# A change to a kernel

A Trainium2 kernel in raw Bass. Each change is traced through the code before it is run; then its result is given, and at the end why.

## The inputs

From the reference program:

~~~python
kernel_name = 'mk_early_fusion_d2_tok_img512_r4_9637b3'
~~~

The reference program's inputs, by name, type and shape:

~~~text
x: float32 [128, 64, 64, 3]
txt: float32 [128, 32, 128]
L0_tok_conv_w: float32 [16, 16, 15, 128]
L0_tok_conv_b: float32 [128]
L0_tok_gamma: float32 [128]
L0_tok_beta: float32 [128]
L0_tok_dense_w: float32 [128, 128]
L0_tok_dense_b: float32 [128]
L0_attn_W_in: float32 [256, 128]
L0_attn_W_x: float32 [120, 128]
L0_attn_W_dt: float32 [128, 24]
L0_attn_b_dt: float32 [128]
L0_attn_A_log: float32 [128, 48]
L0_attn_D_param: float32 [128]
L0_attn_W_out: float32 [128, 128]
L0_attn_gamma: float32 [128]
L0_attn_beta: float32 [128]
L0_ffn_router_w: float32 [128, 8]
L0_ffn_w1: float32 [8, 128, 512]
L0_ffn_b1: float32 [8, 512]
L0_ffn_w2: float32 [8, 512, 128]
L0_ffn_b2: float32 [8, 128]
L0_ffn_gamma: float32 [8, 128]
L0_ffn_beta: float32 [8, 128]
L1_attn_Wq: float32 [128, 128]
L1_attn_bq: float32 [128]
L1_attn_Wk: float32 [128, 128]
L1_attn_bk: float32 [128]
L1_attn_Wv: float32 [128, 128]
L1_attn_bv: float32 [128]
L1_attn_W1: float32 [128, 128]
L1_attn_b1: float32 [128]
L1_attn_W2: float32 [128, 128]
L1_attn_b2: float32 [128]
L1_ffn_W1: float32 [8, 128, 256]
L1_ffn_b1: float32 [8, 256]
L1_ffn_W2: float32 [8, 256, 128]
L1_ffn_b2: float32 [8, 128]
L1_ffn_Wg: float32 [128, 8]
L1_ffn_bg: float32 [8]
~~~

## The kernel

This version passes the check below. Parts that the changes do not touch are left out, as marked.

~~~python
from contextlib import ExitStack
import numpy as np
import concourse.bass as bass
# ... lines 4 to 9 stand in the diff
P = 128
B, L, D = 128, 48, 128
IMG_T, TXT_T = 16, 32
T = B * L
TILES = T // P
NG = T // 512
GT = 4
AG = T // 384
NS, DTR = 48, 24
E0, F0 = 8, 512
E1, F1 = 8, 256
KC = 9
KR = 108
TOPK = int(3 * np.log(L))
BIG = 3.0e38
# ... lines 25 to 30 stand in the diff
    out = {"ident": np.eye(P)}
    def rows(n):
        re = [(k, 0) for k in range(n // 2 + 1)]
        return re + [(k, 1) for k in range(1, n // 2)]
    def forward(n, pos, swap):
        m = np.zeros((len(pos), n))
        for r, (k, im) in enumerate(rows(n)):
            if swap and k in (0, n // 2):
                continue
            a = 2 * np.pi * k * pos / n
            m[:, r] = -np.sin(a) if im != swap else np.cos(a)
# ... lines 42 to 59 left out
    hold = np.zeros((L, 2 * L - 1))
# ... lines 61 to 81 left out
CONSTS = constants()
def after(eng, semaphore, n):
    eng.wait_ge(semaphore, n + HEAD)
class Own:
    def __init__(self, eng, semaphore, per_turn=0, spare=None):
        self.spare = spare
        self.eng, self.semaphore, self.per_turn, self.turn, self.n = eng, semaphore, per_turn, 0, 0
    def begin(self, turn):
        self.turn, self.n = turn, 0
    def done(self, ins):
        self.n += 1
        ins.then_inc(self.semaphore, 1)
    def wait(self):
        after(self.eng, self.semaphore, self.turn * self.per_turn + self.n)
    def link(self, ins):
        self.done(ins)
        self.wait()
    def hold(self):
        self.wait()
        self.eng.sem_inc(self.spare, 1)
    def end(self):
        assert self.n == self.per_turn, self.n
def build(nc, a, consts, out):
    root = ExitStack()
    def opener(ctx):
        def sb(name, shape, dt=F32):
# ... lines 108 to 114 stand in the diff
    def row_bcast(ap, n=P):
        return ap.partition_broadcast(n)
    with root:
        sb = opener(root)
        bank = [root.enter_context(nc.psum_tensor(f"bank{i}", [P, 512], F32)) for i in range(8)]
        cst = sb("cst", [P, CONSTS.shape[1]])
        def con(name):
            at, r, c = CONST_COLS[name]
# ... lines 123 to 130 stand in the diff
        moe(nc, a, locals(), first=False)
def front(nc, a, consts, g):
    bank, cst, ident, h_tok = g["bank"], g["cst"], g["ident"], g["h_tok"]
    opener, semaphores, head_start, row_bcast = g["opener"], g["semaphores"], g["head_start"], g["row_bcast"]
    with ExitStack() as ctx:
        sb = opener(ctx)
        h0T = sb("h0T", [P, T])
        w_inT = sb("w_inT", [P, 256])
        w_xT = sb("w_xT", [P, DTR + 2 * NS])
        w_dtT = sb("w_dtT", [DTR, P])
        w_outT = sb("w_outT", [P, P])
        ones_mean = sb("ones_mean", [P, P])
        ones = sb("ones", [P, P])
        embed(nc, a, consts, g, locals())
        gT = sb("gT", [P, T])
        selective_scan(nc, a, g, locals())
        scan_residual(nc, a, g, locals())
def embed(nc, a, consts, g, f):
# ... lines 149 to 155 stand in the diff
        img = [sb(f"img{i}", [P, 18, 198]) for i in range(2)]
        wsh = [sb(f"wsh{i}", [KR, KC, D]) for i in range(5)]
        wc = wsh[0]
        patch = sb("patch", [P, 4, 18 * 54])
        xT = sb("xT", [KR, KC, 4, P])
        txt = sb("txt", [P, 32, D])
        w_in = sb("w_in", [P, 2, P])
        w_x = sb("w_x", [DTR + 2 * NS, P])
        w_dt = sb("w_dt", [P, DTR])
        w_out = sb("w_out", [P, P])
        dense = sb("dense", [P, P])
        cols = sb("cols", [P, 4])
        cb = sb("cb", [P, D])
# ... lines 169 to 174 left out
        rs = sb("rs", [P, 4])
        mhalf = sb("mhalf", [P, 4])
        (s_img0, s_img1, s_w, s_wz, s_zero, s_txt, s_wsum, s_tr, s_ev, s_conv, s_y, s_var, s_rs, s_yn, s_ynT, s_ynTc,
         s_dense, s_h0, s_tt, s_tc, s_wt, s_wtc, s_dve, s_small, s_pl, s_cst, s_patch) = g["semaphores"](
# ... lines 179 to 186 left out
        def dense_of(pe, t):
            pe.wait_ge(s_yn, t + 1)
            for j in range(4):
                mm = pe.transpose(bank[4][:, j * P:(j + 1) * P], yn[:, j, :], ident)
            mm.then_inc(s_ynT, 1)
# ... lines 192 to 196 left out
        with nc.Block() as block:
            @block.sync
            def _(sp):
                sp.dma_start(cst[:], consts).then_inc(s_cst, 16)
                def load_image(t):
                    im = img[t % 2]
                    landed = (s_img0, s_img1)[t % 2]
                    if t >= 2:
                        sp.wait_ge(s_patch, 4 * (t - 1))
                    sp.dma_start(im[:, 1:17, 3:195], x_rows[P * t:P * (t + 1)]).then_inc(landed, 16)
                    for i in range(3):
                        src = x_img[32 * t:32 * (t + 1)]
                        sp.dma_start(im[i + 1::4, 0, 3:195], src[:, i, 15]).then_inc(landed, 16)
                        sp.dma_start(im[i::4, 17, 3:195], src[:, i + 1, 0]).then_inc(landed, 16)
                sp.wait_ge(s_zero, 2)
# ... lines 212 to 218 left out
            def _(act):
                for dst, src in ((w_in[:], a["L0_attn_W_in"].rearrange("(h e) d -> e h d", h=2)),
# ... lines 221 to 226 left out
                    act.dma_start(dst, src).then_inc(s_small, 16)
                act.wait_ge(s_small, 16 * 9)
                for n, (dst, src) in enumerate(((w_inT[:], bank[6][:, 0:256]), (w_xT[:], bank[6][:, 256:376]),
                                                (w_dtT[:], bank[7][0:DTR, 0:P]), (w_outT[:], bank[7][:, P:2 * P]))):
                    act.wait_ge(s_wt, 1)
                    nc.scalar.activation(dst, src, ACT.Copy).then_inc(s_wtc, 1)
                for q in range(8):
                    act.wait_ge(s_tt, q + 1)
                    nc.scalar.activation(
                        h0T[:].rearrange("p (b t) -> p b t", t=L)[:, 16 * q:16 * (q + 1), IMG_T:L],
                        bank[6 + q % 2][:].rearrange("p (b t) -> p b t", t=TXT_T), ACT.Copy).then_inc(s_tc, 1)
                for t in range(IT):
                    for k in range(KC):
                        act.wait_ge(s_tr, KC * t + k + 1)
                        if t >= 1 and k == 0:
                            act.wait_ge(s_conv, t)
                        nc.scalar.activation(xT[:, k], bank[(KC * t + k) % 2][0:KR].rearrange("p (j q) -> p j q", j=4),
                                             ACT.Copy).then_inc(s_ev, 1)
# ... lines 245 to 251 left out
            def _(pool):
# ... lines 253 to 255 left out
                for s, (du, dv) in enumerate(shifts):
                    for ul in range(2):
                        first = (ul - du) % 2
# ... lines 259 to 274 left out
            def _(pe):
# ... lines 276 to 283 left out
                for q in range(8):
# ... lines 285 to 288 left out
                    for c in range(4):
                        mm = pe.transpose(bank[6 + q % 2][:, c * P:(c + 1) * P], txt[:, 4 * q + c, :], ident)
                    mm.then_inc(s_tt, 1)
                for t in range(IT):
                    pe.wait_ge(s_patch, 4 * (t + 1))
                    for k in range(KC):
# ... lines 295 to 297 left out
                        for j in range(4):
                            mm = pe.transpose(bank[n % 2][0:KR, j * P:(j + 1) * P],
# ... lines 300 to 308 left out
                    for j in range(4):
                        for k in range(KC):
                            mm = pe.matmul(bank[3][:, j * P:(j + 1) * P], xT[:, k, j, :], wc[:, k, :],
# ... lines 312 to 315 left out
            def _(dve):
# ... lines 317 to 319 left out
                def link(ins):
                    own[0] += 1
                    ins.then_inc(s_dve, 1)
                    dve.wait_ge(s_dve, own[0])
# ... lines 324 to 372 left out
def selective_scan(nc, a, g, f):
    bank, cst, ident = g["bank"], g["cst"], g["ident"]
# ... lines 375 to 377 left out
    N = 384
    with ExitStack() as ctx:
        sb = g["opener"](ctx)
        xc, sq, ve, rs, xl = (sb(n, [P, N]) for n in ("xc", "sq", "sve", "srs", "sxl"))
# ... lines 382 to 389 left out
        mhalf = sb("mhalf2", [P, N])
# ... lines 391 to 397 left out
        dec, hh, acc, seg = (sb(n, [P, N]) for n in ("dec", "hh", "acc", "seg"))
        s_sw, s_a, s_scan, s_gen, s_gz, s_wt2, s_gb, s_gm = g["semaphores"](
            ctx, "s_sw", "s_a", "s_scan", "s_gen", "s_gz", "s_wt2", "s_gb", "s_gm")
# ... lines 401 to 408 left out
            def after(self, name):
                if self.head or self.names.index(name):
                    self.wait(name)
# ... lines 412 to 489 left out
        with nc.Block() as block:
# ... lines 491 to 526 left out
            def _(pe):
# ... lines 528 to 532 left out
                for j in range(2):
                    mm = pe.matmul(bank[1][:, j * P:(j + 1) * P], ones[0:NS, :], prod[:, j, :],
# ... lines 535 to 537 left out
                for n in range(NS // 4):
                    if n >= 4:
                        pe.wait_ge(s_gm, n - 3)
                    for j in range(4):
                        k = 4 * n + j
                        mm = pe.matmul(bank[4 + n % 4][:, j * P:(j + 1) * P],
# ... lines 544 to 661 left out
def scan_residual(nc, a, g, f):
    bank, cst, ident, h_tok = g["bank"], g["cst"], g["ident"], g["h_tok"]
    h0T, gT, w_outT = f["h0T"], f["gT"], f["w_outT"]
    with ExitStack() as ctx:
        sb = g["opener"](ctx)
        S = [P, GT, D]
# ... lines 668 to 670 left out
        xl = [sb(f"xl{k}", S) for k in range(2)]
# ... lines 672 to 674 left out
        rs = sb("rrs", [P, 2, GT])
        eps, mhalf = sb("reps", [P, GT]), sb("rmhalf", [P, GT])
        gam, bet = sb("rgam", [P, D]), sb("rbet", [P, D])
        sems = g["semaphores"](ctx, "r_stage", "r_tr", "r_y", "r_h", "r_var", "r_rs", "r_done", "r_own", "r_pool")
        s_stage, s_tr, s_y, s_h, s_var, s_rs, s_done, s_own, s_pool = sems
        s_p, s_c, s_spare = g["semaphores"](ctx, "r_params", "r_consts", "r_spare")
        with nc.Block() as block:
# ... lines 682 to 686 left out
            def _(pool):
                g["head_start"](pool, sems)
# ... lines 689 to 692 left out
                with pool.Fori(0, NG // 2) as i:
                    for k in range(2):
                        t = 2 * i + k
                        own.begin(t)
                        for r in range(2):
                            after(pool, s_var, 2 * t + r + 1)
                            own.link(nc.gpsimd.tensor_tensor(rs[:, r], mv[:, r, :, 1], eps[:], ALU.add))
                            nc.gpsimd.tensor_tensor(rs[:, r], rs[:, r], mhalf[:], ALU.pow).then_inc(s_rs, 1)
                        own.end()
            @block.scalar
            def _(act):
                with act.Fori(0, NG // 2) as i:
                    for k in range(2):
# ... lines 706 to 708 left out
                        act.sem_inc(s_spare, 1)
                        nc.scalar.activation(hs[k][:], h0T[:, bass.ds(t * 512, 512)], ACT.Copy)
                        nc.scalar.activation(gs[k][:], gT[:, bass.ds(t * 512, 512)], ACT.Copy).then_inc(s_stage, 1)
# ... lines 712 to 716 left out
            def _(pe):
                with pe.Fori(0, NG // 2) as i:
                    for k in range(2):
# ... lines 720 to 723 left out
                        for j in range(GT):
                            mm = pe.transpose(bank[k][:, j * P:(j + 1) * P], hs[k][:, j * P:(j + 1) * P], ident)
                        mm.then_inc(s_tr, 1)
                        for j in range(GT):
                            mm = pe.matmul(bank[2 + k][:, j * P:(j + 1) * P], gs[k][:, j * P:(j + 1) * P],
                                           w_outT[:], start=True, stop=True)
                        mm.then_inc(s_y, 1)
            @block.vector
            def _(dve):
                V = nc.vector
                own = Own(dve, s_own, 13, s_spare)
                def stats(x, r):
# ... lines 736 to 741 left out
                    i.then_inc(s_var, 1)
# ... lines 743 to 747 left out
                dve.wait_ge(s_p, 32)
                with dve.Fori(0, NG // 2) as i:
                    for k in range(2):
# ... lines 751 to 760 left out
                        dve.sem_inc(s_spare, 1)
# ... lines 762 to 773 left out
                        V.tensor_tensor(h_tok[:, bass.ds(t * GT, GT), :], xl[k][:], ht[k][:], ALU.add
                                        ).then_inc(s_done, 1)
                        own.end()
def moe(nc, a, g, first):
    bank, cst, ident, h_tok, out = g["bank"], g["cst"], g["ident"], g["h_tok"], g["out"]
    E, F, name = (E0, F0, "L0_ffn") if first else (E1, F1, "L1_ffn")
    FC = F // P
    pre = "m0_" if first else "m1_"
    out_g = out.rearrange("b t d -> (b t) d").rearrange("(c p) d -> p c d", p=P)
    with ExitStack() as ctx:
        sb0 = g["opener"](ctx)
        def sb(n, shape, dt=F32):
            return sb0(pre + n, shape, dt)
# ... lines 787 to 801 stand in the diff
        ex, wm = sb("ex", [P, GT, E]), sb("wm", [P, GT, E])
        den = sb("den", [P, GT, 1])
# ... lines 804 to 823 stand in the diff
                turn(2 * i + 1, 1, i, True)
            turn(NG - 2, 0, NG // 2 - 1, True)
            turn(NG - 1, 1, NG // 2 - 1, False)
        def tiles(ap):
            return ap.rearrange("p (j d) -> p j d", j=GT)
        with nc.Block() as block:
            @block.sync
            def _(sp):
                W1, B1, W2, B2 = (a[f"{name}_{n}"] for n in (("w1", "b1", "w2", "b2") if first
                                                             else ("W1", "b1", "W2", "b2")))
# ... lines 834 to 844 stand in the diff
                if not first:
                    with sp.Fori(0, NG // 2) as i:
                        for k in range(2):
                            t = 2 * i + k
                            after(sp, s_done, t + 1)
                            sp.dma_start(out_g[:, bass.ds(t * GT, GT), :], og[k][:]).then_inc(written[k], 16)
                    sp.wait_ge(s_o0, HEAD + 16 * (NG // 2))
# ... lines 852 to 902 stand in the diff
                            n = (t * E + e) * FC + c
# ... lines 904 to 921 stand in the diff
                copy_wT(0, 0)
                turns(act, turn)
            @block.tensor
            def _(pe):
# ... lines 926 to 946 stand in the diff
                    after(pe, s_done, t)
                    for j in range(GT):
                        mm = pe.matmul(bank[7][:, j * P:(j + 1) * P], wT[k][:, j * P:(j + 1) * P],
                                       bet[:] if first else b2[:], start=True, stop=True)
# ... lines 951 to 970 stand in the diff
                        hidden(t, k, e)
                        if e == 1:
# ... lines 973 to 997 stand in the diff
                    after(dve, s_done, t - 1)
                    own.link(V.tensor_scalar(hg[k][:], h_tok[:, bass.ds(t * GT, GT), :], 1.0, None, ALU.mult))
                    for j in range(GT):
                        i = V.bn_stats(st[:, j], hg[k][:, j])
                    own.done(i)
                    own.hold()
                    for j in range(GT):
                        i = V.bn_aggr(mv[:, j], st[:, j])
                    i.then_inc(s_var, 1)
                    after(dve, s_rs, t + 1)
                    after(dve, s_tr, t - 1)
                    for j in range(GT):
# ... lines 1010 to 1024 stand in the diff
                        i = V.max(m8[:, j], lgx[k][:, j])
                    own.link(i)
                    n = 2 if first else 1
                    own.done(V.tensor_copy(rl[:, :, 0:n], m8[:, :, 0:n]))
                    if first:
                        V.tensor_tensor(ex[:], lgx[k][:, :, 0:E], m8[:, :, 0:1].broadcast_to([P, GT, E]),
                                        ALU.subtract).then_inc(s_exin, 1)
                    own.hold()
                    for j in range(GT):
                        i = V.match_replace(rep[:, j], rl[:, j], lgx[k][:, j], BIG)
                    own.link(i)
                    if first:
                        after(dve, s_ex, t + 1)
                        own.link(V.scalar_tensor_tensor(wm[:], rep[:, :, 0:E], BIG, ex[:], ALU.is_equal, ALU.mult))
                        own.link(V.tensor_reduce(den[:, :, 0], wm[:], AX.X, ALU.add))
                        own.link(V.reciprocal(den[:], den[:]))
# ... lines 1041 to 1075 stand in the diff
                    for j in range(GT):
                        if e == 0:
                            i = V.tensor_scalar(acc[:, j], y[:, j], wg[k][:, j, e:e + 1], None, ALU.mult)
                        else:
                            i = V.scalar_tensor_tensor(acc[:, j], y[:, j], wg[k][:, j, e:e + 1], acc[:, j],
                                                       ALU.mult, ALU.add)
                    i.then_inc(s_yfree, 1)
                    after(dve, s_yfree, n + 1)
                def turn(t, k, pair, ahead):
                    exp_own.begin(t)
# ... lines 1086 to 1101 stand in the diff
                    if first:
                        V.tensor_tensor(h_tok[:, bass.ds(t * GT, GT), :], acc[:], hg[k][:], ALU.add
                                        ).then_inc(s_done, 1)
                    else:
                        after(dve, written[k], pair * 16)
# ... lines 1107 to 1112 stand in the diff
    bank, cst, con, ident, h_tok = g["bank"], g["cst"], g["con"], g["ident"], g["h_tok"]
    NT, NP, L2, W = 3, 4, 2 * L, 384
    with ExitStack() as ctx:
        sb0 = g["opener"](ctx)
        def sb(n, shape, dt=F32):
            return sb0("a_" + n, shape, dt)
        wqkv = sb("wqkv", [P, 4, D])
        bqkv = sb("bqkv", [L2, 4, D])
        w1, w2 = sb("w1", [P, D]), sb("w2", [P, D])
        b1, b2 = sb("b1", [P, 1]), sb("b2", [L2, D])
        hg = [sb(f"hg{k}", [P, NT, D]) for k in range(2)]
        xn = [sb(f"xn{k}", [P, NT, D]) for k in range(2)]
# ... lines 1125 to 1140 left out
        ve, rs = sb("ve", [P, NT]), sb("rs", [P, NT])
        eps, mhalf = sb("eps", [P, NT]), sb("mhalf", [P, NT])
        names = ("var pn rs xn tr xnT qkvb qkv qf kfb kf pq sf ps corr corrc exin ex wl wtr wlT wf wfc vf pv zf pz xsb xs "
                 "r1b r1 yb y ob o ot done den own").split()
        sems = g["semaphores"](ctx, *["a_" + n for n in names])
        (s_var, s_pn, s_rs, s_xn, s_tr, s_xnT, s_qkvb, s_qkv, s_qf, s_kfb, s_kf, s_pq, s_sf, s_ps, s_corr, s_corrc,
         s_exin, s_ex, s_wl, s_wtr, s_wlT, s_wf, s_wfc, s_vf, s_pv, s_zf, s_pz, s_xsb, s_xs, s_r1b, s_r1, s_yb, s_y,
         s_ob, s_o, s_ot, s_done, s_den, s_own) = sems
        s_p, s_c, s_spare = g["semaphores"](ctx, "a_params", "a_consts", "a_spare")
        n_loads = 11
# ... lines 1151 to 1160 left out
        def flat(ap):
            return ap.rearrange("p j d -> p (j d)")
        def pairs(ap):
            return ap.rearrange("p (j d) -> p j d", j=NP)
        with nc.Block() as block:
            @block.sync
            def _(sp):
                for j, n in enumerate("qkv"):
                    sp.dma_start(wqkv[:, j], a[f"L1_attn_W{n}"]).then_inc(s_p, 16)
                    sp.dma_start(bqkv[:, j], a[f"L1_attn_b{n}"].partition_broadcast(L2)).then_inc(s_p, 16)
                sp.dma_start(w1[:], a["L1_attn_W1"]).then_inc(s_p, 16)
                sp.dma_start(w2[:], a["L1_attn_W2"]).then_inc(s_p, 16)
                sp.dma_start(b1[:], a["L1_attn_b1"].rearrange("(d o) -> d o", o=1)).then_inc(s_p, 16)
                sp.dma_start(b2[:], a["L1_attn_b2"].partition_broadcast(L2)).then_inc(s_p, 16)
                sp.dma_start(wqkv[:, 3], g["consts"][:, 0:P]).then_inc(s_p, 16)
            @block.gpsimd
            def _(pool):
                g["head_start"](pool, sems)
                nc.gpsimd.memset(eps[:], 1e-5).then_inc(s_c, 1)
                nc.gpsimd.memset(mhalf[:], -0.5).then_inc(s_c, 1)
                nc.gpsimd.memset(rl[:], -BIG).then_inc(s_c, 1)
                nc.gpsimd.memset(bqkv[:, 3], 0.0).then_inc(s_c, 1)
                pool.wait_ge(s_c, 4)
                def norm(t, k):
                    after(pool, s_var, t + 1)
                    nc.gpsimd.tensor_tensor(ve[:], mv[:, :, 1], eps[:], ALU.add).then_inc(s_pn, 1)
                    after(pool, s_pn, t + 1)
                    nc.gpsimd.tensor_tensor(rs[:], ve[:], mhalf[:], ALU.pow).then_inc(s_rs, 1)
                turns(pool, norm, lambda t, k: None)
            @block.scalar
            def _(act):
                act.wait_ge(s_p, 16 * n_loads)
                A = nc.scalar.activation
                def first_half(t, k):
                    after(act, s_tr, t + 1)
                    A(xnT[k][:], bank[0][:, 0:W], ACT.Copy).then_inc(s_xnT, 1)
                    after(act, s_kfb, t + 1)
                    after(act, s_ps, t)
                    A(flat(kf[:]), bank[0][0:L2, :], ACT.Copy).then_inc(s_kf, 1)
                    after(act, s_corr, t + 1)
                    A(corr[k][:].rearrange("p b t -> p (b t)"), bank[2][:, 0:W], ACT.Copy).then_inc(s_corrc, 1)
                    after(act, s_exin, t + 1)
                    A(ew[:], ew[:], ACT.Exp).then_inc(s_ex, 1)
                def second_half(t, k):
                    after(act, s_wtr, t + 1)
                    A(flat(wlT[k][:]), bank[4][0:L2, :], ACT.Copy).then_inc(s_wlT, 1)
# ... lines 1207 to 1220 left out
            def _(pe):
# ... lines 1222 to 1224 left out
                def first_half(t, k):
                    after(pe, s_xn, t + 1)
                    after(pe, s_kf, t)
                    for j in range(NT):
                        mm = pe.transpose(bank[0][:, j * P:(j + 1) * P], xn[k][:, j], ident)
# ... lines 1230 to 1245 left out
                    for j in range(NP):
                        o = bank[2][:, j * L2:(j + 1) * L2]
                        pe.matmul(o, pq[:, j], con("idft_q"), start=True, stop=False)
                        mm = pe.matmul(o, ps[:, j], con("idft_s"), start=False, stop=True)
                    mm.then_inc(s_corr, 1)
                def second_half(t, k):
# ... lines 1252 to 1254 left out
                    for j in range(NP):
                        mm = pe.transpose(bank[4][0:L2, j * P:(j + 1) * P], wv[:, j], ident)
# ... lines 1257 to 1271 left out
                    for j in range(NP):
                        pe.matmul(bank[7][:, j * L2:(j + 1) * L2], qkv[k][:, 3, j], con("decT"), start=True,
                                  stop=False, skip_group_check=True)
                        for v in range(2):
                            o = bank[7][:, j * L2 + v * L:j * L2 + (v + 1) * L]
                            pe.matmul(o, pv[v][:, j], con("iext_v"), start=False, stop=False, skip_group_check=True)
                            mm = pe.matmul(o, pz[v][:, j], con("iext_s"), start=False, stop=(v == 1),
# ... lines 1279 to 1284 left out
                    for j in range(NP):
                        o = bank[5][0:L2, j * P:(j + 1) * P]
                        pe.matmul(o, r1[:, j * L2:(j + 1) * L2], w2[:], start=True, stop=False)
                        mm = pe.matmul(o, xs[:, j * L2:(j + 1) * L2], ident, start=False, stop=True)
                    mm.then_inc(s_yb, 1)
                    after(pe, s_y, t + 1)
                    for j in range(NP):
                        mm = pe.matmul(bank[6][:, j * L2:(j + 1) * L2], ysb[:, j], con("decT"), start=True, stop=True)
                    mm.then_inc(s_ob, 1)
                    after(pe, s_o, t + 1)
                    for j in range(NT):
                        mm = pe.transpose(bank[7][:, j * P:(j + 1) * P], oT[:, j * P:(j + 1) * P], ident)
# ... lines 1297 to 1384 left out
def kernel(**inputs):
# ... lines 1386 to 1396 left out
    consts = nc.dram_tensor("in_consts_dram", CONSTS.shape, F32, kind="ExternalInput").ap()
# ... lines 1398 to 1401 left out
~~~

## The check

Each version is built for the chip and then run in the instruction-level simulator with its race detector on. The run must end, and the outputs must be finite and agree with the reference within bounds. A version can fail by a data race, a semaphore race, a deadlock, NaN or inf, wrong values, a read of memory that it has not written, or a refusal by the build. The simulator fills memory that was never written with NaN and refuses most reads of bytes that still belong to an earlier tile. The race detector takes semaphore waits and drains, with what follows from them, as order. Queue order serves between TensorE's matmuls and transposes, except in the row-tile case below; on another engine it does not order a compute instruction's write after an earlier compute instruction's read, whatever the distance. It also counts as data races, when nothing orders them, two engines on one PSUM bank and 32-partition quadrant, reads included; two matmuls from different row tiles of one tiling mode into one bank and quadrant; and two Pool instructions in which different Q7 cores both read or both write the same 16 partitions, the cores being counted from each operand's start partition. A wait on an engine's compute instruction covers its earlier compute instructions. Most reads of SBUF or PSUM bytes last written under another tensor's name are refused, padding included.

## Change 1, to the kernel above

~~~diff
--- before.py
+++ after.py
@@ -4,6 +4,7 @@
 from concourse import mybir
 F32 = mybir.dt.float32
 I32 = mybir.dt.int32
+F16 = mybir.dt.float16
 ALU = mybir.AluOpType
 ACT = mybir.ActivationFunctionType
 AX = mybir.AxisListType
@@ -25,6 +26,7 @@
 FMAX = 3.4028234e38
 EXP_OVER = 88.72283
 HEAD = 64
+XS, WS = 16.0, 1024.0
 CONST_COLS = {}
 def constants():
     t = np.arange(L)
@@ -108,7 +110,9 @@
             return ctx.enter_context(nc.sbuf_tensor(name, shape, dt))
         return sb
     def semaphores(ctx, *names):
-        return [ctx.enter_context(nc.semaphore(n)) for n in names]
+        made = [nc.alloc_semaphore(n) for n in names]
+        ctx.callback(nc.clear_and_free_semaphores, made)
+        return made
     def head_start(pool, sems):
         for s in sems:
             pool.sem_inc(s, HEAD)
@@ -123,8 +127,8 @@
             return cst[0:r, at:at + c]
         ident = con("ident")
         h_tok = sb("h_tok", [P, TILES, D])
-        s_load = root.enter_context(nc.semaphore("s_load"))
-        s_out = root.enter_context(nc.semaphore("s_out"))
+        s_params = [root.enter_context(nc.semaphore(f"s_params{i}")) for i in range(2)]
+        s_written = [root.enter_context(nc.semaphore(f"s_written{i}")) for i in range(2)]
         front(nc, a, consts, locals())
         moe(nc, a, locals(), first=True)
         attention(nc, a, locals())
@@ -149,7 +153,6 @@
     bank, cst, ident = g["bank"], g["cst"], g["ident"]
     h0T, w_inT, w_xT, w_dtT, w_outT = f["h0T"], f["w_inT"], f["w_xT"], f["w_dtT"], f["w_outT"]
     ones_mean, ones = f["ones_mean"], f["ones"]
-    s_load = g["s_load"]
     with ExitStack() as ctx:
         sb = g["opener"](ctx)
         IT = 4
@@ -787,15 +790,24 @@
         S = [P, GT, D]
         w1 = sb("w1", [P, E, F])
         w2 = sb("w2", [P, E, FC, D])
+        w1h, w1l = sb("w1h", [P, E, F], F16), sb("w1l", [P, E, F], F16)
+        w2h, w2l = sb("w2h", [P, E, FC, D], F16), sb("w2l", [P, E, FC, D], F16)
+        rth, rtl = sb("rth", [P, E], F16), sb("rtl", [P, E], F16)
+        if first:
+            b2f, b2h, b2l = sb("b2f", [33, E, D]), sb("b2h", [33, E, D], F16), sb("b2l", [33, E, D], F16)
+            b2p = sb("b2p", [33, E, D], F16)
+            xs_row = sb("xs_row", [33, P], F16)
+            id16 = sb("id16", [P, P], F16)
         b1r, b1 = sb("b1r", [E * FC, P]), sb("b1", [P, E * FC])
-        b2 = sb("b2", [P, E, D]) if first else sb("b2", [E, D])
+        b2 = None if first else sb("b2", [E, D])
         router = sb("router", [P, E])
         gam = sb("gam", [P, E, D]) if first else None
         bet = sb("bet", [E, D]) if first else sb("bg", [P, E])
         xf = [sb(f"xf{k}", S) for k in range(2)]
         hg = [sb(f"hg{k}", S) for k in range(2)]
-        xfT = [sb(f"xfT{k}", [P, 512]) for k in range(2)]
-        hid = [sb(f"hid{k}", [P, FC, 512]) for k in range(2)]
+        xTh, xTl = ([sb(f"xT{p}{k}", [P, 512], F16) for k in range(2)] for p in "hl")
+        hf = [sb(f"hf{k}", [P, FC, 512]) for k in range(2)]
+        hh, hl = ([sb(f"h{p}{k}", [P, FC, 512], F16) for k in range(2)] for p in "hl")
         lgx = [sb(f"lgx{k}", [P, GT, 16]) for k in range(2)]
         m8, rl = sb("m8", [P, GT, 8]), sb("rl", [P, GT, 8])
         rep = sb("rep", [P, GT, 16])
@@ -804,20 +816,37 @@
         wg = [sb(f"wg{k}", [P, GT, E]) for k in range(2)]
         wT = [sb(f"wT{k}", [E, 512]) for k in range(2)]
         st, mv, rs, ve = sb("st", [P, GT, 6]), sb("mv", [P, GT, 2]), sb("rs", [P, GT]), sb("ve", [P, GT])
-        yx = [sb(f"yx{k}", S) for k in range(2)]
+        z = sb("z", S)
         st2, mv2 = sb("st2", [P, 2, GT, 6]), sb("mv2", [P, 2, GT, 2])
         ve2, rs2 = sb("ve2", [P, 2, GT]), sb("rs2", [P, 2, GT])
         og = None if first else [sb(f"og{k}", S) for k in range(2)]
         eps, eps2, mhalf = sb("eps", [P, GT]), sb("eps2", [P, GT]), sb("mhalf", [P, GT])
         acc = sb("acc", S)
-        names = "var rs xf tr xfT logit lg exin ex wg wtr wT hid relu y yfree var2 pow2 rs2 bias done dn de pn".split()
+        names = ("var rs xf tr xTh xTl logit lg exin ex wg wtr wT hid hf hh hlv hlp y yfree var2 pow2 rs2 bias done dn de "
+                 "pn").split()
         sems = g["semaphores"](ctx, *[pre + n for n in names])
-        (s_var, s_rs, s_xf, s_tr, s_xfT, s_logit, s_lg, s_exin, s_ex, s_wg, s_wtr, s_wT, s_hid, s_relu, s_y, s_yfree,
-         s_var2, s_pow2, s_rs2, s_bias, s_done, s_dn, s_de, s_pn) = sems
-        s_p, s_c, s_spare, s_o0, s_o1, s_b1 = g["semaphores"](
-            ctx, *[pre + n for n in ("params", "consts", "spare", "out0", "out1", "b1_turned")])
+        (s_var, s_rs, s_xf, s_tr, s_xTh, s_xTl, s_logit, s_lg, s_exin, s_ex, s_wg, s_wtr, s_wT, s_hid, s_hf, s_hh,
+         s_hlv, s_hlp, s_y, s_yfree, s_var2, s_pow2, s_rs2, s_bias, s_done, s_dn, s_de, s_pn) = sems
+        s_o0, s_o1 = g["s_written"]
+        s_p = g["s_params"][0 if first else 1]
+        s_c, s_spare, s_b1, s_high, s_low = g["semaphores"](
+            ctx, *[pre + n for n in ("consts", "spare", "b1_turned", "high", "low")])
+        HB = (0, 1, 2, 6)
+        NV = FC // 2
+        split = [(router, rth, rtl), (w1, w1h, w1l), (w2, w2h, w2l)]
+        if first:
+            split += [(b2f, b2h, b2l)]
         written = (s_o0, s_o1)
-        n_loads = 7 if first else 6
+        n_loads = 8 if first else 6
+        n_c = 9 if first else 6
+        n_low = len(split) + (1 if first else 0)
+        def flat(x):
+            return x[:] if len(x.shape) == 2 else x[:].rearrange(
+                "p e d -> p (e d)" if len(x.shape) == 3 else "p e c d -> p (e c d)")
+        def n_bank(e, c):
+            return (e * FC + c) % 4
+        def pairs_of(xh, xl, yh, yl):
+            return ((xh, yh), (xh, yl), (xl, yh))
         def turns(eng, turn):
             with eng.Fori(0, NG // 2 - 1) as i:
                 turn(2 * i, 0, i, True)
@@ -834,11 +863,13 @@
                 loads = [(router[:], a["L0_ffn_router_w"] if first else a["L1_ffn_Wg"]),
                          (w1[:], W1.rearrange("e d f -> d e f")),
                          (w2[:].rearrange("q e c d -> q (e c) d"), W2.rearrange("e (c q) d -> q (e c) d", q=P)),
-                         (b2[:], B2.partition_broadcast(P) if first else B2)]
+                         ]
                 if first:
+                    sp.wait_ge(s_c, 1)
+                    loads += [(b2f[r:r + 1], B2.unsqueeze(0)) for r in (0, 32)]
                     loads += [(gam[:], a["L0_ffn_gamma"].partition_broadcast(P)), (bet[:], a["L0_ffn_beta"])]
                 else:
-                    loads += [(bet[:], a["L1_ffn_bg"].partition_broadcast(P))]
+                    loads += [(b2[:], B2), (bet[:], a["L1_ffn_bg"].partition_broadcast(P))]
                 for dst, src in loads:
                     sp.dma_start(dst, src).then_inc(s_p, 16)
                 sp.dma_start(b1r[:], B1.rearrange("e (c q) -> (e c) q", q=P)).then_inc(s_p, 16)
@@ -852,51 +883,61 @@
                     sp.wait_ge(s_o1, HEAD + 16 * (NG // 2))
             @block.gpsimd
             def _(pool):
-                g["head_start"](pool, sems + [s_o0, s_o1])
+                if first:
+                    nc.gpsimd.memset(b2f[:], 0.0).then_inc(s_c, 1)
+                    nc.gpsimd.memset(b2p[:], 0.0).then_inc(s_c, 1)
+                    nc.gpsimd.memset(xs_row[:], XS).then_inc(s_c, 1)
+                g["head_start"](pool, sems + ([] if first else [s_o0, s_o1]))
                 nc.gpsimd.memset(eps[:], 1e-5).then_inc(s_c, 1)
-                nc.gpsimd.memset(eps2[:], 1e-6).then_inc(s_c, 1)
+                nc.gpsimd.memset(eps2[:], 1e-6 * (XS * WS) ** 2).then_inc(s_c, 1)
                 nc.gpsimd.memset(mhalf[:], -0.5).then_inc(s_c, 1)
                 for x in lgx:
                     nc.gpsimd.memset(x[:], -BIG).then_inc(s_c, 1)
                 nc.gpsimd.memset(rl[:], -BIG).then_inc(s_c, 1)
-                pool.wait_ge(s_c, 6)
+                pool.wait_ge(s_c, n_c)
                 def norm(t):
                     after(pool, s_var, t + 1)
                     nc.gpsimd.tensor_tensor(ve[:], mv[:, :, 1], eps[:], ALU.add).then_inc(s_pn, 1)
                     after(pool, s_pn, t + 1)
                     nc.gpsimd.tensor_tensor(rs[:], ve[:], mhalf[:], ALU.pow).then_inc(s_rs, 1)
+                def scales(t, k, e):
+                    n, q = t * E + e, e % 2
+                    if e == 0:
+                        after(pool, s_wg, t + 1)
+                    after(pool, s_var2, n + 1)
+                    nc.gpsimd.tensor_tensor(ve2[:, q], mv2[:, q, :, 1], eps2[:], ALU.add).then_inc(s_pow2, 1)
+                    after(pool, s_pow2, 2 * n + 1)
+                    nc.gpsimd.tensor_tensor(ve2[:, q], ve2[:, q], mhalf[:], ALU.pow).then_inc(s_pow2, 1)
+                    after(pool, s_pow2, 2 * n + 2)
+                    nc.gpsimd.tensor_tensor(rs2[:, q], ve2[:, q], wg[k][:, :, e], ALU.mult).then_inc(s_rs2, 1)
                 def turn(t, k, pair, ahead):
                     for e in range(E):
                         if e == 2 and ahead:
                             norm(t + 1)
-                        if first:
-                            n = t * E + e
-                            q = e % 2
-                            if e == 0:
-                                after(pool, s_wg, t + 1)
-                            after(pool, s_var2, n + 1)
-                            nc.gpsimd.tensor_tensor(ve2[:, q], mv2[:, q, :, 1], eps2[:], ALU.add).then_inc(s_pow2, 1)
-                            after(pool, s_pow2, 2 * n + 1)
-                            nc.gpsimd.tensor_tensor(ve2[:, q], ve2[:, q], mhalf[:], ALU.pow).then_inc(s_pow2, 1)
-                            after(pool, s_pow2, 2 * n + 2)
-                            nc.gpsimd.tensor_tensor(rs2[:, q], ve2[:, q], wg[k][:, :, e], ALU.mult).then_inc(s_rs2, 1)
+                        for c in range(NV, FC):
+                            after(pool, s_hh, (t * E + e) * FC + c + 1)
+                            nc.gpsimd.tensor_tensor(hl[e % 2][:, c], hf[e % 2][:, c], hh[e % 2][:, c], ALU.subtract
+                                                    ).then_inc(s_hlp, 1)
+                        if first and e >= 1:
+                            scales(t, k, e - 1)
+                    if first:
+                        scales(t, k, E - 1)
                 norm(0)
                 turns(pool, turn)
             @block.scalar
             def _(act):
                 act.wait_ge(s_p, 16 * n_loads)
-                def copy_xfT(t, k):
+                def copy_xT(t, k):
                     after(act, s_tr, t + 1)
-                    after(act, s_hid, (t - 1) * E * FC)
-                    after(act, s_logit, t - 1)
-                    nc.scalar.activation(xfT[k][:], bank[5][:], ACT.Copy).then_inc(s_xfT, 1)
+                    after(act, s_y, (t - 1) * E)
+                    nc.scalar.activation(xTh[k][:], bank[5][:], ACT.Copy, scale=XS).then_inc(s_xTh, 1)
                 def exp_gates(t):
                     after(act, s_exin, t + 1)
                     nc.scalar.activation(ex[:], ex[:], ACT.Exp).then_inc(s_ex, 1)
                 def copy_wT(t, k):
                     after(act, s_wtr, t + 1)
                     after(act, s_bias, t - 1)
-                    nc.scalar.activation(wT[k][:], bank[6][0:E, :], ACT.Copy).then_inc(s_wT, 1)
+                    nc.scalar.activation(wT[k][:], bank[5][0:E, :], ACT.Copy).then_inc(s_wT, 1)
                 def turn(t, k, pair, ahead):
                     for e in range(E):
                         for c in range(FC):
@@ -904,18 +945,24 @@
                             after(act, s_hid, n + 1)
                             if c == 0:
                                 after(act, s_y, t * E + e - 1)
-                            nc.scalar.activation(hid[e % 2][:, c], bank[c % 2][:], ACT.Relu,
-                                                 bias=b1[:, e * FC + c:e * FC + c + 1]).then_inc(s_relu, 1)
+                            for dst, done in ((hf, s_hf), (hh, s_hh)):
+                                nc.scalar.activation(dst[e % 2][:, c], bank[HB[n_bank(e, c)]][:], ACT.Relu,
+                                                     bias=b1[:, e * FC + c:e * FC + c + 1], scale=1.0 / WS
+                                                     ).then_inc(done, 1)
                         if ahead:
                             if e == 3:
-                                copy_xfT(t + 1, 1 - k)
+                                copy_xT(t + 1, 1 - k)
                             if e == 5 and first:
                                 exp_gates(t + 1)
                             if e == 6:
                                 copy_wT(t + 1, 1 - k)
+                for n, (x, hi, lo) in enumerate(split):
+                    nc.scalar.activation(flat(hi), flat(x), ACT.Copy, scale=WS).then_inc(s_high, 1)
+                if not first:
+                    nc.scalar.activation(b2[:], b2[:], ACT.Copy, scale=XS * WS).then_inc(s_high, 1)
                 act.wait_ge(s_b1, 1)
-                nc.scalar.activation(b1[:], bank[2][:, 0:E * FC], ACT.Copy).then_inc(s_b1, 1)
-                copy_xfT(0, 0)
+                nc.scalar.activation(b1[:], bank[2][:, 0:E * FC], ACT.Copy, scale=XS).then_inc(s_b1, 1)
+                copy_xT(0, 0)
                 act.wait_ge(s_b1, 2)
                 if first:
                     exp_gates(0)
@@ -926,21 +973,23 @@
                 pe.wait_ge(s_p, 16 * n_loads)
                 def turn_tokens(t, k):
                     after(pe, s_xf, t + 1)
-                    after(pe, s_xfT, t)
+                    after(pe, s_wT, t)
                     for j in range(GT):
                         mm = pe.transpose(bank[5][:, j * P:(j + 1) * P], xf[k][:, j], ident)
                     mm.then_inc(s_tr, 1)
+                def tile_of(x, j):
+                    return x[:, j * P:(j + 1) * P]
                 def logits(t, k):
-                    after(pe, s_xfT, t + 1)
-                    after(pe, s_wT, t)
-                    for j in range(GT):
-                        mm = pe.matmul(bank[6][:, j * E:(j + 1) * E], xfT[k][:, j * P:(j + 1) * P], router[:],
-                                       start=True, stop=True)
+                    after(pe, s_xTl, t + 1)
+                    for j in range(GT):
+                        parts = pairs_of(tile_of(xTh[k], j), tile_of(xTl[k], j), rth[:], rtl[:])
+                        for n, (x, y) in enumerate(parts):
+                            mm = pe.matmul(bank[5][:, j * E:(j + 1) * E], x, y, start=(n == 0), stop=(n == 2))
                     mm.then_inc(s_logit, 1)
                 def turn_weights(t, k):
                     after(pe, s_wg, t + 1)
                     for j in range(GT):
-                        mm = pe.transpose(bank[6][0:E, j * P:(j + 1) * P], wg[k][:, j], ident)
+                        mm = pe.transpose(bank[5][0:E, j * P:(j + 1) * P], wg[k][:, j], ident)
                     mm.then_inc(s_wtr, 1)
                 def bias(t, k):
                     after(pe, s_wT, t + 1)
@@ -951,20 +1000,30 @@
                     mm.then_inc(s_bias, 1)
                 def hidden(t, k, e):
                     if e == 0:
-                        after(pe, s_xfT, t + 1)
+                        after(pe, s_xTl, t + 1)
                     for c in range(FC):
                         n = (t * E + e) * FC + c
-                        after(pe, s_relu, n - 1)
-                        pe.matmul(bank[c % 2][:], w1[:, e, c * P:(c + 1) * P], xfT[k][:], start=True, stop=True
-                                  ).then_inc(s_hid, 1)
-                def output(t, e):
-                    after(pe, s_relu, (t * E + e + 1) * FC)
+                        after(pe, s_hh, n - 3)
+                        w = slice(c * P, (c + 1) * P)
+                        for i, (x, y) in enumerate(pairs_of(w1h[:, e, w], w1l[:, e, w], xTh[k][:], xTl[k][:])):
+                            mm = pe.matmul(bank[HB[n_bank(e, c)]][:], x, y, start=(i == 0), stop=(i == 2))
+                        mm.then_inc(s_hid, 1)
+                def output(t, k, e):
+                    q = e % 2
+                    after(pe, s_hh, (t * E + e + 1) * FC)
+                    after(pe, s_hlv, (t * E + e + 1) * NV)
+                    after(pe, s_hlp, (t * E + e + 1) * (FC - NV))
                     after(pe, s_yfree, t * E + e - 1)
                     for j in range(GT):
+                        parts = []
                         for c in range(FC):
-                            mm = pe.matmul(bank[3 + e % 2][:, j * P:(j + 1) * P],
-                                           hid[e % 2][:, c, j * P:(j + 1) * P], w2[:, e, c, :],
-                                           start=(c == 0), stop=(c == FC - 1))
+                            parts += pairs_of(tile_of(hh[q][:, c], j), tile_of(hl[q][:, c], j), w2h[:, e, c],
+                                              w2l[:, e, c])
+                        if first:
+                            parts += [(tile_of(xTh[k], j), id16[:]), (tile_of(xTl[k], j), id16[:]),
+                                      (xs_row[:], b2p[:, e])]
+                        for n, (x, y) in enumerate(parts):
+                            mm = pe.matmul(tile_of(bank[3 + q], j), x, y, start=(n == 0), stop=(n == len(parts) - 1))
                     mm.then_inc(s_y, 1)
                 def turn(t, k, pair, ahead):
                     for e in range(E):
@@ -973,25 +1032,39 @@
                             bias(t, k)
                         if e == 3 and ahead:
                             turn_tokens(t + 1, 1 - k)
+                        if e == 5 and ahead:
+                            logits(t + 1, 1 - k)
                         if e == 6 and ahead:
                             turn_weights(t + 1, 1 - k)
                         if e >= 1:
-                            output(t, e - 1)
-                        if e == 3 and ahead:
-                            logits(t + 1, 1 - k)
-                    output(t, E - 1)
+                            output(t, k, e - 1)
+                    output(t, k, E - 1)
+                pe.wait_ge(s_low, n_low)
+                if not first:
+                    pe.wait_ge(s_high, len(split) + 1)
+                else:
+                    pe.wait_ge(s_c, n_c)
                 pe.transpose(bank[2][:, 0:E * FC], b1r[:], ident[0:E * FC, 0:E * FC]).then_inc(s_b1, 1)
                 turn_tokens(0, 0)
                 logits(0, 0)
+                pe.wait_ge(s_b1, 2)
                 turn_weights(0, 0)
                 turns(pe, turn)
             @block.vector
             def _(dve):
                 V = nc.vector
                 dve.wait_ge(s_p, 16 * n_loads)
-                dve.wait_ge(s_c, 6)
+                dve.wait_ge(s_c, n_c)
+                for n, (x, hi, lo) in enumerate(split):
+                    dve.wait_ge(s_high, n + 1)
+                    V.scalar_tensor_tensor(flat(lo), flat(x), WS, flat(hi), ALU.mult, ALU.subtract).then_inc(s_low, 1)
+                if first:
+                    dve.wait_ge(s_low, len(split))
+                    V.tensor_copy(b2p[0:1], b2h[0:1])
+                    V.tensor_copy(b2p[32:33], b2l[32:33])
+                    V.tensor_scalar(id16[:], ident, WS, None, ALU.mult).then_inc(s_low, 1)
                 norm_own = Own(dve, s_dn, 8 if first else 5, s_spare)
-                exp_own = Own(dve, s_de, (5 * E - 1 if first else 0) + 1, s_spare)
+                exp_own = Own(dve, s_de, (2 * E if first else 0) + 1, s_spare)
                 def norm(t, k):
                     own = norm_own
                     own.begin(t)
@@ -1010,15 +1083,21 @@
                         i = V.tensor_scalar(xf[k][:, j], hg[k][:, j], mv[:, j, 0:1], rs[:, j:j + 1],
                                             ALU.subtract, ALU.mult)
                     i.then_inc(s_xf, 1)
+                def low_tokens(t, k):
+                    after(dve, s_xTh, t + 1)
+                    after(dve, s_y, (t - 1) * E)
+                    V.scalar_tensor_tensor(xTl[k][:], bank[5][:], XS, xTh[k][:], ALU.mult, ALU.subtract
+                                           ).then_inc(s_xTl, 1)
                 def route(t, k):
                     own = norm_own
                     after(dve, s_logit, t + 1)
-                    lb = bank[6][:, 0:GT * E].rearrange("p (j e) -> p j e", j=GT)
+                    lb = bank[5][:, 0:GT * E].rearrange("p (j e) -> p j e", j=GT)
                     if first:
-                        V.tensor_copy(lgx[k][:, :, 0:E], lb).then_inc(s_lg, 1)
+                        V.tensor_scalar(lgx[k][:, :, 0:E], lb, 1.0 / (XS * WS), None, ALU.mult).then_inc(s_lg, 1)
                     else:
-                        V.tensor_tensor(lgx[k][:, :, 0:E], lb, bet[:].unsqueeze(1).broadcast_to([P, GT, E]),
-                                        ALU.add).then_inc(s_lg, 1)
+                        V.scalar_tensor_tensor(lgx[k][:, :, 0:E], lb, 1.0 / (XS * WS),
+                                               bet[:].unsqueeze(1).broadcast_to([P, GT, E]), ALU.mult, ALU.add
+                                               ).then_inc(s_lg, 1)
                     after(dve, s_lg, t + 1)
                     dve.sem_inc(s_spare, 1)
                     for j in range(GT):
@@ -1041,35 +1120,41 @@
                         V.tensor_tensor(wg[k][:], wm[:], den[:].broadcast_to([P, GT, E]), ALU.mult
                                         ).then_inc(s_wg, 1)
                     else:
-                        V.tensor_scalar(wg[k][:], rep[:, :, 0:E], BIG, None, ALU.is_equal).then_inc(s_wg, 1)
+                        V.tensor_scalar(wg[k][:], rep[:, :, 0:E], BIG, 1.0 / (XS * WS), ALU.is_equal, ALU.mult
+                                        ).then_inc(s_wg, 1)
                     own.end()
-                def taken(t, k, e):
-                    own, q, n = exp_own, e % 2, t * E + e
+                def lows(t, e):
+                    for c in range(NV):
+                        after(dve, s_hh, (t * E + e) * FC + c + 1)
+                        V.tensor_tensor(hl[e % 2][:, c], hf[e % 2][:, c], hh[e % 2][:, c], ALU.subtract
+                                        ).then_inc(s_hlv, 1)
+                def moments(t, e):
+                    q, n = e % 2, t * E + e
+                    y = tiles(bank[3 + q][:])
                     after(dve, s_y, n + 1)
-                    V.tensor_tensor(yx[q][:], tiles(bank[3 + q][:]), b2[:, e].unsqueeze(1).broadcast_to(S), ALU.add
-                                    ).then_inc(s_yfree, 1)
-                    after(dve, s_yfree, n + 1)
-                    own.link(V.tensor_tensor(yx[q][:], yx[q][:], xf[k][:], ALU.add))
-                    for j in range(GT):
-                        i = V.bn_stats(st2[:, q, j], yx[q][:, j])
-                    own.done(i)
-                    own.hold()
+                    for j in range(GT):
+                        i = V.bn_stats(st2[:, q, j], y[:, j])
+                    exp_own.done(i)
+                    exp_own.hold()
                     for j in range(GT):
                         i = V.bn_aggr(mv2[:, q, j], st2[:, q, j])
                     i.then_inc(s_var2, 1)
                 def weighed(t, e):
-                    own, q = exp_own, e % 2
-                    after(dve, s_rs2, t * E + e + 1)
-                    for j in range(GT):
-                        i = V.tensor_scalar(yx[q][:, j], yx[q][:, j], mv2[:, q, j, 0:1], rs2[:, q, j:j + 1],
-                                            ALU.subtract, ALU.mult)
-                    own.link(i)
-                    ge = gam[:, e].unsqueeze(1).broadcast_to(S)
-                    if e == 0:
-                        own.link(V.tensor_tensor(acc[:], yx[q][:], ge, ALU.mult))
-                    else:
-                        own.link(V.tensor_tensor(yx[q][:], yx[q][:], ge, ALU.mult))
-                        own.link(V.tensor_tensor(acc[:], acc[:], yx[q][:], ALU.add))
+                    q, n = e % 2, t * E + e
+                    y = tiles(bank[3 + q][:])
+                    after(dve, s_rs2, n + 1)
+                    for j in range(GT):
+                        i = V.scalar_tensor_tensor(z[:, j], y[:, j], mv2[:, q, j, 0:1], gam[:, e], ALU.subtract,
+                                                   ALU.mult)
+                    i.then_inc(s_yfree, 1)
+                    after(dve, s_yfree, n + 1)
+                    for j in range(GT):
+                        if e == 0:
+                            i = V.tensor_scalar(acc[:, j], z[:, j], rs2[:, q, j:j + 1], None, ALU.mult)
+                        else:
+                            i = V.scalar_tensor_tensor(acc[:, j], z[:, j], rs2[:, q, j:j + 1], acc[:, j], ALU.mult,
+                                                       ALU.add)
+                    exp_own.link(i)
                 def chosen(t, k, e):
                     n, y = t * E + e, tiles(bank[3 + e % 2][:])
                     after(dve, s_y, n + 1)
@@ -1086,16 +1171,24 @@
                     for e in range(E):
                         if e == 2 and ahead:
                             norm(t + 1, 1 - k)
+                        if e == 4 and ahead:
+                            low_tokens(t + 1, 1 - k)
+                        lows(t, e)
+                        if first:
+                            if e >= 1:
+                                moments(t, e - 1)
+                            if e >= 2:
+                                weighed(t, e - 2)
+                        elif e >= 1:
+                            chosen(t, k, e - 1)
                         if e == 5 and ahead:
                             route(t + 1, 1 - k)
-                        if first:
-                            taken(t, k, e)
-                            if e >= 1:
-                                weighed(t, e - 1)
-                        else:
-                            chosen(t, k, e)
                     if first:
+                        moments(t, E - 1)
+                        weighed(t, E - 2)
                         weighed(t, E - 1)
+                    else:
+                        chosen(t, k, E - 1)
                     after(dve, s_bias, t + 1)
                     exp_own.link(V.tensor_tensor(acc[:], acc[:], tiles(bank[7][:]), ALU.add))
                     exp_own.end()
@@ -1107,6 +1200,7 @@
                         V.tensor_tensor(og[k][:], acc[:], hg[k][:], ALU.add).then_inc(s_done, 1)
                     after(dve, s_done, t + 1)
                 norm(0, 0)
+                low_tokens(0, 0)
                 route(0, 0)
                 turns(dve, turn)
 def attention(nc, a, g):
~~~

### Trace

1. Hunks in order.
- F16, XS=16 and WS=1024 are added. `semaphores` now uses `alloc_semaphore` plus one clear-and-free callback. Root gets `s_params[2]` and `s_written[2]`; `s_load` and `s_out` go.
- moe gets fp16 high/low halves of router, w1, w2 and b2, plus `b2p`, `xs_row`, `id16`, `xTh/xTl`, `hf/hh/hl` and `z`. `yx`, `xfT` and `hid` go.
- Hidden banks become 0, 1, 2, 6. Bank 5 serves tokens, logits and turned weights; banks 3 and 4 hold y.
- Pool computes some low halves and its scales move one expert later. ACT writes hf and hh. PE runs three products. DVE gets `lows`, `low_tokens`, `moments` and `weighed`.

2. Counts. First: router, w1, w2, two b2f rows, gam, bet, b1r = 8 = `n_loads`. Second: 3+2+1 = 6. `s_c`: first 3+3+2+1 = 9, second 6. `n_low`: 4+1 = 5, or 3. `exp_own`: 8 moments + 8 weighed + 1 = 17 = 2E+1; in the second layer, 1. `norm_own`: 2 in norm, 3 in route, 3 more when first: 8 or 5. Every assertion holds.

3. Space for the first moe, bytes per partition. w1+w2 take 32768 and their halves 32768. The b2 family takes 10240. gam+bet take about 4.6K; xf, hg and xT 12288; hf 16384; hh+hl 16384; wT 4096; z+acc 4096; small ones about 3K; h_tok 24576. That is near 161K plus cst, well under about 208K. This closes by a wide margin.

4. Startup of b2. Does the b2f memset race with the row DMAs? `sp.wait_ge(s_c, 1)` is met by the first Pool increment, which is the b2f memset. ACT waits for all 128 of `s_p`, and so inherits that memset. DVE takes `b2l` after `s_high` 4, then waits `s_low` 4 before `V.tensor_copy(b2p[32:33], b2l[32:33])`; the b2p memset is behind `s_c` 9. id16's increment makes `s_low` 5, and PE waits 5 and `s_c` 9. All 33 rows of b2p and xs_row are written. Partition starts 0 and 32 are quadrant starts.

5. Startup cycle? ACT splits without waiting on PE, DVE follows `s_high`, PE follows `s_low`, then transposes b1 into bank 2, and ACT copies it. norm(0) gives xf, then tokens, xTh, xTl, logits, route, exp, weights. PE's `pe.wait_ge(s_b1, 2)` comes before any hidden write to bank 2. No cycle.

6. Hidden banks. `n_bank=(e*FC+c)%4`; E*FC is 32 or 16, so the cycle continues across turns. Index n reuses the bank of n-4, and `after(pe, s_hh, n - 3)` means n-4's hh read is complete, with the hf read earlier on the same engine. For n=0..3 the target is at most 64, met by the head start. For n=27 it is 24, so index 23 has been read.

7. Bank 5 in turn t for t+1. `turn_tokens` waits `s_wT` t+1, so the old weights have been read. ACT reads after `s_tr`. DVE reads after `s_xTh`, so the two readers do not overlap. `logits` waits `s_xTl` t+2, route waits `s_logit`, `turn_weights` waits `s_wg`, which follows the lb read, and copy_wT waits `s_wtr`. Every hand-over is covered, collisions included.

8. xTh/xTl reuse. In the first layer their last readers in t-2 are the outputs of expert 7 through id16, hence `s_y` (t-1)*E. Both writers wait for that, and PE's earlier logits and hidden matmuls are covered.

9. hf/hh/hl reuse. ACT at expert e, c=0 waits `s_y` tE+e-1, so output(e-2) is done; that output had waited `s_hlv` and `s_hlp`, so both subtractors had finished reading hf. DVE and Pool write hl only after `s_hh` of e, which inherits the same wait. For FC=4, NV=2 each takes two chunks; for FC=2, one each. The written chunks are disjoint.

10. y banks. output(e) waits `s_yfree` tE+e-1, so expert e-2 has been consumed. In the first layer `weighed` increments it after z, and moments came earlier on DVE. The second uses `chosen`, one increment per expert as well.

11. Statistics reuse. moments(e) writes st2/mv2[q] again. weighed(e-2) came before it on DVE, waited `s_rs2` (thus bn_aggr and Pool's reads of mv2) and then waited its own `s_yfree`, which closes its mean reads. Pool's ve2/rs2 overwrite waits `s_var2` of e, which follows that `s_rs2` wait and the `exp_own.link` of e-2. z is read behind the `s_yfree` wait, and the link closes its readers before the next write.

12. Deadlock in a middle turn. PE step e: hidden(e), then output(e-1), needing lows(e-1) and weighed(e-3), both in DVE step e-1 or before. DVE step e: lows(e), moments(e-1), weighed(e-2); the last needs scales(e-2), in Pool step e-1. Pool step e needs hh(e), then moments(e-1). At e=5, PE logits needs low_tokens from DVE step 4, which needs xTh from the end of ACT step 3. Route in DVE step 5 needs logits and, when first, exp after ACT's hh(5); that needs hidden(5) and output(3). PE turn_weights at 6 needs route; hidden(6) before it needs only hh through expert 5. Last: moments(7) needs output(7), which needs weighed(5), DVE step 7. With `ahead` false only the look-ahead pieces drop.

13. Scale. Psum is 16·1024·xw; relu's 1/1024 and b1·16 give 16h. y is 16384 times the true sum: hidden, id16 residual and b2 all share it. eps2 is 1e-6·16384², so the normalised value is unscaled. Second layer: wg carries 1/16384, and b2 carries 16384 against wT. Logits are divided by 16384. fp16 ranges stay far under 65504 for weights of usual size, and the dropped low·low term is near 2^-22 relative.

14. Operand rules. `weighed` and `low_tokens` each take one PSUM tensor input. Writes into PSUM come only from TensorE. Pool touches SBUF only. Does the K=33 product clash with the K=128 ones in banks 3/4? They start on the same row and are not two row tiles of one tiling mode. Each j group completes before the next `start`, so clearing bits in the bank harms no open sum.

15. Semaphore lifetime. Clears come when the ExitStack leaves, after each Block. How the builder orders the batched clear is not printed, and the Trainium skill does not say. `s_written` gets its HEAD only in the second moe, where it is waited on; `s_params` are separate per layer. Whether an omitted line still names `s_load` cannot be seen.

16. Weighing. No printed line yields a fault. The riskiest new access is bank 5's triple use with two readers of the tokens, closed by `after(dve, s_xTh, t + 1)` and `after(pe, s_xTl, t + 1)`. The residual risk is the batched semaphore clear and precision. The forecast is a pass.

Verdict before the run: it passes the check (chance of passing: 80 in 100).

### Result

The version failed with a semaphore race.

~~~text
SemaphoreRace: SP (I-829) increments semaphore 104:s_sw from 0 to 16 but is not ordered after Pool (I-825), which cleared it: on hardware the increment may land before that and be discarded.
~~~

## Trying a fix

The message says that SP's I-829 raises `s_sw`, semaphore 104, from 0 to 16 unordered after Pool's clear, I-825. The 16 is a DMA's completion; the DMA likely stands among left-out lines. `embed` leaves its ExitStack, `ctx.callback(nc.clear_and_free_semaphores, made)` clears on Pool and frees the numbers, and `selective_scan` takes 104 again. A Pool clear holds back no other engine, so SP may run ahead of it. The change's `alloc_semaphore` lines set this off. The second moe's `s_high` on ACT is exposed likewise, behind root's `s_params` only. A repair has to order every engine after a clear. The `nc.semaphore` contexts passed with such reuse; restoring them in the helper covers every stage, where single waits would mend one each.

~~~diff
--- before.py
+++ after.py
@@ -111,7 +111,5 @@
         return sb
     def semaphores(ctx, *names):
-        made = [nc.alloc_semaphore(n) for n in names]
-        ctx.callback(nc.clear_and_free_semaphores, made)
-        return made
+        return [ctx.enter_context(nc.semaphore(n)) for n in names]
     def head_start(pool, sems):
         for s in sems:
~~~

Each semaphore is again released by the context under which the earlier version passed, `a_params` being raised by SP at once in both. The split products, the root semaphores and the new bank plan stay. The count is no obstacle: a moe holds 33 beside four at root, out of 256. The risks are that the earlier pass rested on something other than the context's ordering, and that the first race hid a fault in the new moe code. A pass is likely. Chance of passing: 82 in 100.

The patched version stopped with an error in the simulator.

~~~text
RuntimeError: Attempt to update semaphore #129 m1_high but uncleared and last updated by s_cst
~~~

### A second try, on top of the first

The first try's clear race is gone, but its patch fell short: it also took away the only clear, and its cause misjudged the contexts, which evidently free numbers uncleared. The earlier version passed because it never came round to a used number. The message: `m1_high` received #129, last updated by `s_cst`. With `embed` from 104 on, `s_cst`, its 26th name, is 129. Then 27, 8, 12, 33 and 42 names end at 225; `m1_high`, 32nd of 33, falls past 255. Numbers freed last-first give 130 to `m1_b1_turned` and 129 to `m1_high`. From 104, 152 remain and 155 are asked. Three must go. In the second moe `exin`, `ex`, `var2`, `pow2` and `rs2` serve only branches under `first`; leaving them out there needs no clear, hence no ordering of one.

~~~diff
--- before.py
+++ after.py
@@ -823,7 +823,9 @@
         names = ("var rs xf tr xTh xTl logit lg exin ex wg wtr wT hid hf hh hlv hlp y yfree var2 pow2 rs2 bias done dn de "
                  "pn").split()
-        sems = g["semaphores"](ctx, *[pre + n for n in names])
+        used = [n for n in names if first or n not in ("exin", "ex", "var2", "pow2", "rs2")]
+        sems = g["semaphores"](ctx, *[pre + n for n in used])
+        made = dict(zip(used, sems))
         (s_var, s_rs, s_xf, s_tr, s_xTh, s_xTl, s_logit, s_lg, s_exin, s_ex, s_wg, s_wtr, s_wT, s_hid, s_hf, s_hh,
-         s_hlv, s_hlp, s_y, s_yfree, s_var2, s_pow2, s_rs2, s_bias, s_done, s_dn, s_de, s_pn) = sems
+         s_hlv, s_hlp, s_y, s_yfree, s_var2, s_pow2, s_rs2, s_bias, s_done, s_dn, s_de, s_pn) = [made.get(n) for n in names]
         s_o0, s_o1 = g["s_written"]
         s_p = g["s_params"][0 if first else 1]
~~~

The second moe now takes 28 numbers, 226 to 253, so 150 of the 152 are used and none comes round again. The five names become None there; the printed uses of `s_exin`, `s_ex`, `s_var2`, `s_pow2` and `s_rs2` all stand under `first`, and the head start takes only `sems`, `s_o0` and `s_o1`. The unpacking still yields 28 values. The remaining risk is a fault in the second layer's split arithmetic or waits that the stop hid. A pass is likely. Chance of passing: 83 in 100.

The patched version passed the check.

The pass bears out that no number need come round again; that `embed` starts at 104 is inferred from #129 and the place of `s_cst` among the printed names, and the 152 then follows from the 256 semaphores per NeuronCore that the Trainium skill (Trainium Architecture — The Big Picture) states. The patch cures the race by having nothing cleared and retaken, but gives up the change's batched clear and reuse. It was not run on a chip. The first try guessed: "The `nc.semaphore` contexts passed with such reuse" and "The count is no obstacle" are false: by the second message the contexts leave a number that is taken again uncleared, and the phases ask for 155 numbers where 152 remain. For the same reason restoring the contexts did not cover every stage. "A repair has to order every engine after a clear" is too strict: the patch that passed takes no number twice and needs no clear to be ordered.

## Why change 1 failed

The deciding rule comes from the first message: an increment must be ordered after the clear of its semaphore. No printed line makes SP wait for Pool there (the SP lines of `selective_scan` and the waits on `s_sw` are left out), and the engines run their own instruction streams, synchronised only through semaphores. What protected these lines before the change was likely distinct numbers: two at root and 27, 8, 12, 30, 42 and 30 names make 151, so nothing had to be taken twice.

The second message gives another rule: a number that is taken again with another name's count still on it must have been cleared before its first update. The first try broke it, because the change's 159 names no longer fit without reuse.

A chip could be harmed by the race: a lost increment leaves a wait on `s_sw` unmet, which is a hang (not run).

The trace in hindsight. Step 15 stopped short. It reached the place, "How the builder orders the batched clear is not printed", and left it as residual risk. It asked about the clear and not about what comes after it: the first increment of the next phase on another engine.

As far as the lines are printed, the callback is the last thing `embed` emits; only the allocation of `gT` stands before `selective_scan`, which takes new semaphores through the same helper. The end of the earlier `nc.Block()` comes before the callback, so it cannot order later SP work after Pool's clear. Only the builder or an omitted line could have added that order, and the forecast of a pass relied on it without a line. Step 16 was therefore wrong to say "No printed line yields a fault", though it did keep the batched clear as a residual risk.

Step 2 counted increments but not semaphores. Summing the names over all phases gives 159 against 151 before. Only with the start at 104, which the messages supply, does that sum show that the change needs reuse where the earlier kernel likely did not, and so that the clear had become part of its correctness. The patched version brings the sum down to 154, root included, and takes no number twice.

To carry over. When a change replaces a managed semaphore's release by a hand-written clear and free between phases, look for an order after the clear: the end of the block before it does not order the next phase's first increment on another engine. Sum the semaphores over all phases too, and compare the sum with the numbers that the kernel can take, since numbers that are never taken twice need no such clear.
